# A change to a kernel

A Trainium2 kernel in raw Bass. Each change is traced through the code before it is run; then its result is given, and at the end why.

## The inputs

The reference program's inputs, by name, type and shape:

~~~text
x: float32 [2, 2048, 512]
ctx_1024: float32 [2, 77, 512]
mask_BxSxS2_ik1: int32 [2, 2048, 77]
L0_xattn_gamma: float32 [512]
L0_xattn_beta: float32 [512]
L0_ffn_qw: float32 [512, 512]
L0_ffn_qb: float32 [512]
L0_ffn_kw: float32 [512, 128]
L0_ffn_kb: float32 [128]
L0_ffn_vw: float32 [512, 128]
L0_ffn_vb: float32 [128]
L0_ffn_ow: float32 [512, 512]
L0_ffn_ob: float32 [512]
L0_ffn_gate_w: float32 [512, 8]
L0_ffn_w1: float32 [8, 512, 1024]
L0_ffn_w2: float32 [8, 1024, 512]
L0_ffn_norm1_w: float32 [512]
L0_ffn_norm2_w: float32 [512]
~~~

## The kernel

This version passes the check below. Parts that the changes do not touch are left out, as marked.

~~~python
from contextlib import ExitStack
import concourse.bass as bass
from concourse import mybir
F32 = mybir.dt.float32
F32R = mybir.dt.float32r
I32 = mybir.dt.int32
U32 = mybir.dt.uint32
ALU = mybir.AluOpType
ACT = mybir.ActivationFunctionType
AXX = mybir.AxisListType.X
P = 128
B, S, D = 2, 2048, 512
# ... lines 13 to 15 left out
H, KV, HD = 16, 4, 32
G = H // KV
CH = 512
TT = CH // P
NC = N // CH
# ... lines 21 to 23 left out
TOKEN, EXPERTS, WEIGHTS, DX = D, D + 1, D + 3, D + 16
# ... lines 25 to 49 left out
def f32(ap):
    return ap.bitcast(F32)
def mm3(nc, out, ah, al, bh, bl, start, stop):
    nc.tensor.matmul(out, ah, bh, start=start, stop=False)
    nc.tensor.matmul(out, ah, bl, start=False, stop=False)
    return nc.tensor.matmul(out, al, bh, start=False, stop=stop)
# ... lines 56 to 62 left out
def phase_project(nc, x, ctx, mask, gamma, beta, qw, qb, kw, kb, vw, vb, ob, x1_d, y_d, qh_d, ql_d, kh_d, kl_d, v_d, lead):
# ... lines 64 to 66 left out
    with Scope(nc, "p1") as s:
# ... lines 68 to 123 left out
        prT_made, o_mm, att_made, rinv_made = (s.sem(n) for n in ("prT_made", "o_mm", "att_made", "rinv_made"))
# ... lines 125 to 244 left out
        def _(act):
# ... lines 246 to 255 left out
            nc.scalar.activation(ctx_t[:, 0, :, :], ps_t[:, 0, 0:DK * P].rearrange("p (k n) -> p k n", k=DK)[:, :, 0:CT], ACT.Copy).then_inc(ctx_t_made, 1)
            act.wait_ge(ctx_tr, 2)
            nc.scalar.activation(ctx_t[:, 1, :, :], ps_t[:, 1, 0:DK * P].rearrange("p (k n) -> p k n", k=DK)[:, :, 0:CT], ACT.Copy).then_inc(ctx_t_made, 1)
            def queries_out(c, first=False):
                for k in range(DK):
# ... lines 261 to 263 left out
                    nc.scalar.activation(qT[:, k, :], ps_t[:, k % 2, :], ACT.Copy).then_inc(qT_made, 1)
# ... lines 265 to 272 left out
            def probabilities_out(c, first=False):
# ... lines 274 to 276 left out
                nc.scalar.activation(prT[:], ps_pt[0:CT, :], ACT.Copy).then_inc(prT_made, 1)
            def attention_out(c, ts, first=False):
                if not first:
                    act.wait_ge(x1_made, TT * c)
                for t in ts:
                    act.wait_ge(o_mm, TT * c + t + 1)
                    nc.scalar.activation(att[:, t, :], ps_o[:, t % 2, :], ACT.Copy).then_inc(att_made, 1)
            def y_high(c, ks, first=False):
                if not first:
                    act.wait_ge(pj_mm, NM * c)
                for k in ks:
                    act.wait_ge(y_tr, DK * c + k + 1)
                    nc.scalar.activation(yTh[:, k, :], ps_t[:, k % 2, :], ACT.Copy).then_inc(yh_made, 1)
            def high(c, n, first=False):
                m = STEPS[n]
                if m == VALUES:
                    return
                if not first and m in (0, 2, KEYS):
                    act.wait_ge({0: qa_st, 2: qb_st, KEYS: k_st}[m], 32 * c)
                act.wait_ge(pj_mm, NM * c + n + 1)
                nc.scalar.activation(hi[:, m, :], ps_pj[:, n % 2, :], ACT.Identity, bias=b_col[:, m:m + 1]).then_inc(hi_made, 1)
            def values_out(c, first=False):
# ... lines 299 to 301 left out
                nc.scalar.activation(val[:], ps_pt[:].rearrange("p (t n) -> p t n", t=TT), ACT.Copy).then_inc(val_made, 1)
# ... lines 303 to 327 left out
            for k in range(DK):
                nc.scalar.activation(w_hi[:, k, :], w_raw[:, k, :], ACT.Copy).then_inc(wh_made, 1)
# ... lines 330 to 338 left out
        def _(dve):
# ... lines 340 to 348 left out
            def head_statistics(c, first=False):
# ... lines 350 to 357 left out
                nc.vector.tensor_scalar(pen[:], MK[:, c % 2], 0, NEG, ALU.is_equal, ALU.mult).then_inc(pen_made, 1)
            def head_normalise(c, first=False):
# ... lines 360 to 363 left out
                for t in range(TT):
                    nc.vector.tensor_scalar(qn[:, t, :], X[:, c % 2, t, :], mv[:, 0, t, 0:1], rstd[:, 0, t:t + 1],
                                            ALU.subtract, ALU.mult).then_inc(qn_made, 1)
            def softmax(c, first=False):
# ... lines 368 to 371 left out
                nc.vector.scalar_tensor_tensor(lg[:], ps_lg[:, :, 0:CT], float(D) ** -0.5, pen[:], ALU.mult, ALU.add).then_inc(lg_made, 1)
# ... lines 373 to 375 left out
                nc.vector.tensor_scalar(nmx[:], mx[:], -1.0, None, ALU.mult).then_inc(nmx_made, 1)
            def attention_statistics(c):
# ... lines 378 to 382 left out
                nc.vector.tensor_tensor(vr[:], mv[:, 1, :, 1], rinv[:], ALU.mult).then_inc(vr1, 1)
                dve.wait_ge(vr1, 2 * c + 1)
                nc.vector.tensor_tensor(vr[:], vr[:], rinv[:], ALU.mult).then_inc(vr1, 1)
            def attention_scaled(c):
                dve.wait_ge(rs[1], c + 1)
                nc.vector.tensor_tensor(s2[:], rstd[:, 1, :], rinv[:], ALU.mult).then_inc(s2_made, 1)
                for t in range(TT):
                    nc.vector.scalar_tensor_tensor(att[:, t, :], att[:, t, :], mv[:, 1, t, 0:1], gamma_row[:],
                                                   ALU.subtract, ALU.mult).then_inc(att_n, 1)
            def attention_added(c, first=False):
# ... lines 393 to 397 left out
                for t in range(TT):
                    dve.wait_ge(att_n, TT * c + t + 1)
                    nc.vector.scalar_tensor_tensor(x1[:, t, :], att[:, t, :], s2[:, t:t + 1], xb[:, t, :],
                                                   ALU.mult, ALU.add).then_inc(x1_made, 1)
            def y_normalise(c, first=False):
# ... lines 403 to 407 left out
                for t in range(TT):
                    nc.vector.tensor_scalar(y[:, t, :], x1[:, t, :], mv[:, 2, t, 0:1], rstd[:, 2, t:t + 1],
                                            ALU.subtract, ALU.mult).then_inc(y_made, 1)
            def second_low(c, first=False):
                for k in range(DK):
                    dve.wait_ge(yh_made, DK * c + k + 1)
                    nc.vector.tensor_tensor(yTl[:, k, :], ps_t[:, k % 2, :], f32(yTh[:, k, :]), ALU.subtract).then_inc(yl_made, 1)
            def projected(c, n, first=False):
                m = STEPS[n]
                if m == VALUES:
                    dve.wait_ge(pj_mm, NM * c + n + 1)
                    if not first:
                        dve.wait_ge(v_tr, c)
                    nc.vector.tensor_scalar(vT[:], ps_pj[:, n % 2, :], b_col[:, m:m + 1], None, ALU.add).then_inc(pj_out, 1)
                else:
                    if not first and m in (0, 2, KEYS):
                        dve.wait_ge({0: qa_st, 2: qb_st, KEYS: k_st}[m], 32 * c)
                    dve.wait_ge(hi_made, (NM - 1) * c + min(n, 4) + 1)
                    nc.vector.scalar_tensor_tensor(lo[:, m, :], ps_pj[:, n % 2, :], b_col[:, m:m + 1], f32(hi[:, m, :]),
                                                   ALU.add, ALU.subtract).then_inc(pj_out, 1)
# ... lines 428 to 464 left out
            for k in range(DK):
                dve.wait_ge(wh_made, k + 1)
                nc.vector.tensor_tensor(w_lo[:, k, :], w_raw[:, k, :], f32(w_hi[:, k, :]), ALU.subtract).then_inc(wl_made, 1)
# ... lines 468 to 475 left out
            for n in range(NM):
                projected(NC - 1, n)
                lead_maxima(f"last{n}")
        @block.tensor
        def _(pe):
# ... lines 481 to 506 left out
            def batch(c):
                return slice(c // CB, c // CB + 1)
# ... lines 509 to 517 left out
            def attention(c, ts, first=False):
                pe.wait_ge(prT_made, c + 1)
                for t in ts:
                    if not first or t >= 2:
                        pe.wait_ge(att_made, TT * c + t - 1)
                    nc.tensor.matmul(ps_o[:, t % 2, :], prT[:, t * P:(t + 1) * P], ctx_n[:, batch(c), :].rearrange("p a n -> p (a n)"),
                                     start=True, stop=True).then_inc(o_mm, 1)
            def project(c, n, first=False):
# ... lines 526 to 529 left out
                cols = slice(STEPS[n] * P, (STEPS[n] + 1) * P)
                for k in range(DK):
                    last = mm3(nc, ps_pj[:, n % 2, :], w_hi[:, k, cols], w_lo[:, k, cols], yTh[:, k, :], yTl[:, k, :],
# ... lines 533 to 540 left out
            def lead_scores(part):
                for a in lead_blocks(part):
                    if a == 0:
                        pe.wait_ge(q0_in, 96)
                        pe.wait_ge(att_made, TT * NC)
# ... lines 546 to 592 left out
def phase_attend(nc, y_d, qh_d, ql_d, kh_d, kl_d, v_d, ow, norm1, gate_w, src_d, xe_d, kept, w1, w2):
# ... lines 594 to 601 left out
    INVERT_AT, ATT_AT, LOW_AT = {4: (0,), 5: (1,), 6: (2,), 7: (3,)}, 8, 9
    SQUARES_AT = {(0, 12): 0, (0, 14): 1, (1, 0): 2, (1, 2): 3}
    POWER_AT, NORM_AT, SCALE_AT = (1, 2), {(1, 1): (0, 1), (1, 3): (2, 3)}, {(1, 8): (0, 1), (1, 9): (2, 3)}
    WEIGH_AT, RANK_AT, FINISH_AT = (2, 2), (2, 5), (2, 8)
    EXP_AT, INVERT_1_AT, INVERT_2_AT, SUM_AT = 1, 3, 7, 12
    SENDS = {(3, 1): 0, (3, 3): 1, (3, 5): 2, (3, 7): 3}
    LATE_SENDS = {(0, 1): 4, (0, 3): 5, (0, 5): 6, (0, 7): 7}
    AK, BK, PK = 3, 3, 7
    QK = 3
    NA = G * TT * (S // CH)
# ... lines 612 to 617 stand in the diff
    ZR = 4
    NZ = E * CAP // (P * ZR)
    A_AT = [sum(o.count("A") for o in BASE[:kt]) for kt in range(KT + 1)]
    EARLY = NA - A_AT[TURN]
    assert A_AT[KT] == NA and all("M" not in o for o in BASE[:TURN])
    NS = len(GROUPS)
    assert D_LATE == 1 and min(GROUPS[-1]) >= KT - V_LATE
    ADDS = sorted((tiles[k], n, k) for n, tiles in enumerate(GROUPS) for k in range(1, len(tiles)))
    MULTI = [n for n, tiles in enumerate(GROUPS) if len(tiles) > 1]
    GROUP_OF = {t: n for n, tiles in enumerate(GROUPS) for t in tiles}
# ... lines 628 to 647 left out
    SLOTS = {"first": slots(True, False), "mid": slots(False, False), "last": slots(False, True)}
    START = NA - LED + EARLY + 1
    BASE_1 = START + len(SLOTS["first"])
    PER_CHUNK = len(SLOTS["mid"])
    TAIL = BASE_1 + PER_CHUNK * (NC - 2) + len(SLOTS["last"])
# ... lines 653 to 656 left out
    def slot_of(c, g, kt, pos):
# ... lines 658 to 661 left out
        return count, count % AK
    def last_slot(c, what):
        g, kt, pos = [(g, kt, pos) for g in range(KV) for kt in range(KT) for pos, x in enumerate(ORDER[g][kt]) if x == what][-1]
        return slot_of(c, g, kt, pos)[0] + 1
    with Scope(nc, "p2") as s:
# ... lines 667 to 669 left out
        before = s.sb("before", [P, P])
        ow_hi = s.sb("ow_hi", [P, KV, D], F32R)
        ow_lo = s.sb("ow_lo", [P, KV, D], F32R)
# ... lines 673 to 683 left out
        pvs = s.sb("pvs", [P, CH])
        at_hi = s.sb("at_hi", [P, KV, CH], F32R)
        at_lo = s.sb("at_lo", [P, KV, CH], F32R)
        SR = s.sb("SR", [P, 2, TT, DX])
# ... lines 688 to 712 left out
        ps_a = s.ps("ps_a", [P, AK, CH])
        ps_b = s.ps("ps_b", [P, BK, CH])
        ps_pv = s.ps("ps_pv", [P, CH])
        ps_den = s.ps("ps_den", [P, CH])
# ... lines 717 to 721 left out
        a_mm, a_read, mxv_made, mh_made, ml_made = (s.sem(n) for n in ("a_mm", "a_read", "mxv_made", "mh_made", "ml_made"))
        sc_mm, ex_made, add_made, pv_mm, den_mm = (s.sem(n) for n in ("sc_mm", "ex_made", "add_made", "pv_mm", "den_mm"))
        pvs_made, att_made, ath_made, atl_made = (s.sem(n) for n in ("pvs_made", "att_made", "ath_made", "atl_made"))
        y_in, ss_made, sv_made, rstd_made, normed, sr_made = (s.sem(n) for n in ("y_in", "ss_made", "sv_made", "rstd_made", "normed", "sr_made"))
        lgt_made, fold_made, route, sel_made, exp_made, inv_made, placed, summed = (s.sem(n) for n in ("lgt_made", "fold_made", "route", "sel_made", "exp_made", "inv_made", "placed", "summed"))
        src_st, sent, numbered = (s.sem(n) for n in ("src_st", "sent", "numbered"))
        gate_sem = kept.gate_sem
        dve_const, ones_made, inverted = s.sem("dve_const"), s.sem("ones_made"), s.sem("inverted")
# ... lines 730 to 737 left out
        def _(sp):
# ... lines 739 to 744 left out
            def load(c, g):
# ... lines 746 to 749 left out
                heads = slice(G * HD * g, G * HD * (g + 1))
                for part, src in ((0, qh_d), (1, qh_d), (2, ql_d)):
                    sp.dma_start(f32(QS[unit(c, g) % QK][32 * part:32 * part + 32, :, :]),
                                 src[bass.ds(c, 1), heads, :].rearrange("a (j d) q -> d (a j) q", d=HD)).then_inc(q_in[g], 16)
                if c % CB == 0:
                    if c > 0:
                        hold(sc_mm, NSC * (unit(c, g) - KV + 1))
                        hold(pv_mm, KT * (unit(c, g) - KV + 1))
                    for part, src in ((0, kh_d), (1, kl_d), (2, kh_d)):
                        sp.dma_start(f32(KS[g][32 * part:32 * part + 32, :]).rearrange("d (n q) -> d n q", n=CB),
                                     src[bass.ds(row, CB), HD * g:HD * (g + 1), :].rearrange("n d q -> d n q")).then_inc(q_in[g], 16)
                    load_values(row, g)
            def load_y(c):
# ... lines 763 to 769 left out
                sp.dma_start(SR[:, c % 2, :, 0:D], y_d[bass.ds(c, 1)].rearrange("a (t p) d -> p (a t) d", p=P)).then_inc(y_in, 16)
# ... lines 771 to 774 left out
            def store_src(c):
                hold(sr_made, TT * c + TT)
                sp.dma_start(src_d[c].rearrange("(t p) d -> p t d", p=P), SR[:, c % 2, :, 0:D]).then_inc(src_st, 16)
# ... lines 778 to 804 left out
            sp.dma_start(src_d[NC].rearrange("(t p) d -> p t d", p=P), SR[:, 0, :, 0:D]).then_inc(zero_st, 16)
# ... lines 806 to 814 left out
            for sem in (src_st, y_in):
# ... lines 816 to 819 left out
        def _(pool):
# ... lines 821 to 824 left out
            nc.gpsimd.memset(SR[:, 1, :, D:DX], 0.0).then_inc(const_made, 1)
# ... lines 826 to 838 left out
            nc.gpsimd.tensor_tensor(fold[:], ident[:, 0:E], ident[:, 32:32 + E], ALU.add).then_inc(fold_made, 1)
            for k in range(2, DK):
                pool.wait_ge(fold_made, k - 1)
                nc.gpsimd.tensor_tensor(fold[:], fold[:], ident[:, 32 * k:32 * k + E], ALU.add).then_inc(fold_made, 1)
            nc.gpsimd.memset(SR[:, 0], 0.0).then_inc(zero_made, 1)
            pool.wait_ge(zero_made, 1)
            nc.gpsimd.memset(SR[:, 0, :, EXPERTS:EXPERTS + 2], -1.0).then_inc(zero_made, 1)
            pool.wait_ge(zero_made, 2)
            nc.gpsimd.tensor_copy(SR[:, 0, :, TOKEN], number[:, 1, :]).then_inc(zero_made, 1)
            pool.wait_ge(const_in, 48)
            def add(u, n, first):
                tile, group, k = ADDS[n]
                buf = MULTI.index(group) % 2
                if k == 1:
# ... lines 853 to 857 left out
                    pool.wait_ge(ex_made, NSC * u + G * (tile + 1))
                    nc.gpsimd.tensor_tensor(PP[:, buf, :, :], PR[:, tile_at(u, tile - 1), :, :], PR[:, tile_at(u, tile), :, :], ALU.add).then_inc(add_made, 1)
                else:
                    pool.wait_ge(ex_made, NSC * u + G * (tile + 1))
                    pool.wait_ge(add_made, len(ADDS) * u + n)
                    nc.gpsimd.tensor_tensor(PP[:, buf, :, :], PP[:, buf, :, :], PR[:, tile_at(u, tile), :, :], ALU.add).then_inc(add_made, 1)
            def norm_power(c):
                pool.wait_ge(ss_made, TT * c + TT)
                gate(pool)
                nc.gpsimd.tensor_scalar(sv[:], ss[:], 1.0 / D, RMS_EPS, ALU.mult, ALU.add).then_inc(sv_made, 1)
                pool.wait_ge(sv_made, c + 1)
                nc.gpsimd.tensor_tensor(sr_rstd[:], sv[:], half[:], ALU.pow).then_inc(rstd_made, 1)
            def tile_power(t):
                pool.wait_ge(ss_made, TT * (NC - 1) + t + 1)
                gate(pool)
                nc.gpsimd.tensor_scalar(sv[:, t:t + 1], ss[:, t:t + 1], 1.0 / D, RMS_EPS, ALU.mult, ALU.add).then_inc(sv_made, 1)
                pool.wait_ge(sv_made, NC + t)
                nc.gpsimd.tensor_tensor(sr_rstd[:, t:t + 1], sv[:, t:t + 1], half[:, t:t + 1], ALU.pow).then_inc(rstd_made, 1)
            def norm(c, t):
                pool.wait_ge(ss_made, TT * c + t + 1)
                nc.gpsimd.tensor_tensor(SR[:, c % 2, t, 0:D], SR[:, c % 2, t, 0:D], norm_row[:], ALU.mult).then_inc(normed, 1)
            def step(c, k):
                pool.wait_ge(placed, PLACED * c + k)
            def weigh(c):
                pool.wait_ge(inv_made, 2 * c + 1)
                gate(pool)
                nc.gpsimd.tensor_scalar(wsum[:], sigm[:, :, 0], 1e-6, None, ALU.add).then_inc(placed, 1)
                step(c, 1)
                nc.gpsimd.tensor_tensor(wsum[:], wsum[:], sigm[:, :, 1], ALU.add).then_inc(placed, 1)
            def rank(c, read):
                pool.wait_ge(a_read, read)
                gate(pool)
                nc.gpsimd.tensor_copy(base[:, 0, :], base[:, TT, :]).then_inc(placed, 1)
                for t in range(TT):
                    step(c, 3 + t)
                    nc.gpsimd.tensor_tensor(base[:, t + 1, :], base[:, t, :], rk[:, 1, t, :], ALU.add).then_inc(placed, 1)
                step(c, 7)
                nc.gpsimd.tensor_tensor(prefix[:], rk[:, 0, :, :], base[:, 0:TT, :], ALU.add).then_inc(placed, 1)
                step(c, 8)
                gate(pool)
                nc.gpsimd.tensor_scalar(room[:], prefix[:], float(CAP), None, ALU.is_lt).then_inc(placed, 1)
                step(c, 9)
                nc.gpsimd.tensor_tensor(prefix[:], prefix[:], per_expert(ecap[:]), ALU.add).then_inc(placed, 1)
                step(c, 10)
                for m, of in enumerate((prefix, room)):
                    nc.gpsimd.tensor_tensor(prod[:, m, :, :, :], oh[:], of[:].rearrange("p (a t) e -> p a t e", a=1).broadcast_to((P, 2, TT, E)), ALU.mult).then_inc(placed, 1)
            def finish(c):
# ... lines 905 to 909 left out
                nc.gpsimd.tensor_tensor(wt[:], sigm[:].rearrange("p t k -> p k t"), ok, ALU.mult).then_inc(placed, 1)
                nc.gpsimd.tensor_scalar(far[:], ok, -2.0 * E * CAP, 2.0 * E * CAP, ALU.mult, ALU.add).then_inc(placed, 1)
                nc.gpsimd.tensor_scalar(SR[:, c % 2, :, TOKEN], token[:], float(CH * c), None, ALU.add).then_inc(placed, 1)
                step(c, 13)
                nc.gpsimd.tensor_tensor(SR[:, c % 2, :, WEIGHTS:WEIGHTS + 2].rearrange("p t k -> p k t"), wt[:],
                                        wsum[:].rearrange("p (a t) -> p a t", a=1).broadcast_to((P, 2, TT)), ALU.mult).then_inc(placed, 1)
                step(c, 14)
                nc.gpsimd.tensor_tensor(place[:], slot, far[:], ALU.add).then_inc(placed, 1)
                step(c, 17)
                gate(pool)
                nc.gpsimd.tensor_copy(places[:], place[:]).then_inc(placed, 1)
            def send(c, ns):
                pool.wait_ge(placed, PLACED * (c + 1))
                gate(pool)
                for n in ns:
                    k, t = n // TT, n % TT
                    nc.gpsimd.indirect_dma_start(
                        out=xe_d, out_offset=bass.IndirectOffsetOnAxis(ap=places[:, k, t:t + 1].bitcast(U32), axis=0),
                        in_=SR[:, c % 2, t, :], in_offset=None, bounds_check=E * CAP - 1, oob_is_err=False).then_inc(sent, 16)
            def body(c, first=False, last=False):
                for g in range(KV):
                    for n in range(len(ADDS)):
                        if last and g == KV - 1 and ADDS[n][1] == NS - 1:
                            continue
                        add(unit(c, g), n, first and g == 0)
# ... lines 935 to 958 left out
            rank(NC - 1, TAIL + 2 * TT + 3)
# ... lines 960 to 962 left out
        def _(act):
            ow_raw = PR[:, PK - 1, :, :]
            act.wait_ge(const_in, 48)
            for g in range(KV):
                nc.scalar.activation(ow_hi[:, g, :], ow_raw[:, g, :], ACT.Copy).then_inc(owh_made, 1)
            def exp(c, g, kt, j, first):
# ... lines 969 to 977 left out
                        else:
                            act.wait_ge(den_mm, NS * at + GROUP_OF[old] + 1)
                n = NSC * u + G * kt + j
                act.wait_ge(sc_mm, n + 1)
                nc.scalar.activation(PR[:, tile_at(u, kt), j, :], ps_b[:, n % BK, :], ACT.Exp, scale=SCALE).then_inc(ex_made, 1)
            def values_out(u, first=False):
                act.wait_ge(pv_mm, KT * u)
                if not first:
                    act.wait_ge(att_made, u - 1)
                nc.scalar.activation(pvs[:], ps_pv[:], ACT.Copy).then_inc(pvs_made, 1)
# ... lines 988 to 993 stand in the diff
                    act.wait_ge(ss_made, TT * c + t)
                nc.scalar.activation(sq[:], SR[:, c % 2, t, 0:D], ACT.Square, accum_out=ss[:, t:t + 1]).then_inc(ss_made, 1)
            def scale(c, t):
                act.wait_ge(rstd_made, c + 1)
                act.wait_ge(normed, TT * c + t + 1)
                nc.scalar.activation(SR[:, c % 2, t, 0:D], SR[:, c % 2, t, 0:D], ACT.Copy, scale=sr_rstd[:, t:t + 1]).then_inc(sr_made, 1)
            def sigmoid_exp(c):
                act.wait_ge(route, ROUTES * c + TT)
                nc.scalar.activation(sigm[:], top[:, :, 0:2], ACT.Exp, scale=-1.0).then_inc(exp_made, 1)
                act.wait_ge(exp_made, 2 * c + 1)
                nc.scalar.activation(sigm[:], sigm[:], ACT.Copy, bias=1.0).then_inc(exp_made, 1)
            def body(c, first=False):
                projected = []
                for g in range(KV):
                    values = KT - V_LATE
                    for kt in range(KT):
                        j = 0
                        for pos, what in enumerate(ORDER[g][kt]):
# ... lines 1012 to 1018 left out
                            if what == "O" and not first:
                                projected.append(slot_of(c, g, kt, pos)[0] + 1)
                        if kt == ATT_AT and not (first and g == 0):
                            high(unit(c, g) - 1, (g - 1) % KV)
                        if (g, kt) in SQUARES_AT and not first:
                            squares(c - 1, SQUARES_AT[g, kt], projected[SQUARES_AT[g, kt]])
                        if (g, kt) in SCALE_AT and not first:
                            for t in SCALE_AT[g, kt]:
                                scale(c - 1, t)
                        if g == 2 and not first and kt == EXP_AT:
                            sigmoid_exp(c - 1)
            body(0, first=True)
            for c in range(1, NC - 1):
# ... lines 1032 to 1039 stand in the diff
            for k in range(DK):
                nc.scalar.activation(kept.w1h[:, k, :], kept.w1_raw[:, k, :], ACT.Copy).then_inc(kept.w1h_made, 1)
        @block.vector
        def _(dve):
            ow_raw = PR[:, PK - 1, :, :]
            nc.vector.memset(gw[:], 0.0).then_inc(dve_const, 1)
            def maximum(u, a, at):
                count, bank = at
                dve.wait_ge(a_mm, count + 1)
                if a == 0 and u > 0:
                    dve.wait_ge(mxv_made, u)
                nc.vector.reduce_max(mxp[:, a // (S // CH), a % (S // CH):a % (S // CH) + 1], ps_a[:, bank, :], AXX).then_inc(a_read, 1)
                if a == NA - 1:
                    dve.wait_ge(a_read, count + 1)
                    nc.vector.reduce_max(mxv[:].rearrange("p t j -> p (t j)"), mxp[:], AXX).then_inc(mxv_made, 1)
            def maxima_split(u, at, first=False):
                count, bank = at
                dve.wait_ge(a_mm, count + 1)
                if not first:
                    dve.wait_ge(m_in, 32 * u)
                nc.vector.tensor_scalar(mh[:], ps_a[0:G, bank, :], -1.0, None, ALU.mult).then_inc(mh_made, 1)
                dve.wait_ge(mh_made, u + 1)
                nc.vector.scalar_tensor_tensor(ml[:], ps_a[0:G, bank, :], -1.0, f32(mh[:]), ALU.mult, ALU.subtract).then_inc(ml_made, 1)
                dve.wait_ge(ml_made, u + 1)
                dve.sem_inc(a_read, 1)
            def invert(u, part):
                if part == 0:
                    dve.wait_ge(den_mm, NS * (u + 1))
                cols = slice(part * P, (part + 1) * P)
                nc.vector.reciprocal(ps_den[:, cols], ps_den[:, cols]).then_inc(inverted, 1)
            def attend(u):
                dve.wait_ge(inverted, TT * u + TT)
                dve.wait_ge(pvs_made, u + 1)
                nc.vector.tensor_tensor(ps_den[:], pvs[:], ps_den[:], ALU.mult).then_inc(att_made, 1)
            def low(u, g):
                dve.wait_ge(att_made, u + 1)
                dve.wait_ge(ath_made, u + 1)
                nc.vector.tensor_tensor(at_lo[:, g, :], ps_den[:], f32(at_hi[:, g, :]), ALU.subtract).then_inc(atl_made, 1)
            def project_out(c, t, at):
                count, bank = at
                dve.wait_ge(a_mm, count + 1)
# ... lines 1081 to 1086 stand in the diff
                                               ALU.mult, ALU.mult).then_inc(sr_made, 1)
            def rows_out(c, t, at):
                count, bank = at
                dve.wait_ge(a_mm, count + 1)
                nc.vector.tensor_copy(srT[:, t, :, :], ps_a[:, bank, :].rearrange("p (k n) -> p k n", k=DK)).then_inc(a_read, 1)
            def quarters_out(c, at):
                count, bank = at
                dve.wait_ge(a_mm, count + 1)
                nc.vector.tensor_copy(sq[:], ps_a[:, bank, :]).then_inc(a_read, 1)
            def choose(c, at):
                count, bank = at
                dve.wait_ge(a_mm, count + 1)
                if c > 0:
                    dve.wait_ge(placed, PLACED * c)
                nc.vector.tensor_scalar(lgt[:], ps_a[:, bank, 0:TT * E].rearrange("p (t e) -> p t e", t=TT), 17.5, None, ALU.min).then_inc(lgt_made, 1)
# ... lines 1102 to 1110 left out
                topf = ps_a[:, bank, TT * E:TT * E + 2 * TT].rearrange("p (t k) -> p t k", t=TT)
                first = ps_a[:, bank, 2 * TT * E:3 * TT * E].rearrange("p (t e) -> p t e", t=TT)
# ... lines 1113 to 1116 left out
                nc.vector.tensor_copy(SR[:, c % 2, :, EXPERTS:EXPERTS + 2], topf).then_inc(route, 1)
                dve.wait_ge(route, ROUTES * c + 2 * TT + 3)
                nc.vector.tensor_tensor(sel[:], first, oh[:, 1, :, :], ALU.add).then_inc(sel_made, 1)
                nc.vector.tensor_copy(oh[:, 0, :, :], first).then_inc(a_read, 1)
# ... lines 1121 to 1123 left out
            def invert_sums(c):
                dve.wait_ge(placed, PLACED * c + 2)
                nc.vector.reciprocal(wsum[:], wsum[:]).then_inc(inv_made, 1)
            def ranks_out(c, at):
                count, bank = at
                dve.wait_ge(a_mm, count + 1)
                nc.vector.tensor_copy(rk[:], ps_a[:, bank, 0:2 * TT * E].rearrange("p (m t e) -> p m t e", m=2, t=TT)).then_inc(a_read, 1)
            def sum_chosen(c):
                dve.wait_ge(placed, PLACED * c + 12)
                nc.vector.reduce_sum(chosen[:].rearrange("p m k t -> p (m k t)"), prod[:].rearrange("p m k t e -> p (m k t) e"), AXX).then_inc(summed, 1)
            def split_out_weight(g):
                dve.wait_ge(owh_made, g + 1)
                nc.vector.tensor_tensor(ow_lo[:, g, :], ow_raw[:, g, :], f32(ow_hi[:, g, :]), ALU.subtract).then_inc(owl_made, 1)
            def body(c, first=False, last=False):
                tile = {"O": 0, "R": 0}
                for g in range(KV):
                    u = unit(c, g)
                    for kt in range(KT):
# ... lines 1142 to 1144 left out
                        for pos, what in enumerate(ORDER[g][kt]):
# ... lines 1146 to 1155 left out
                            elif what == "O":
                                project_out(c - 1, tile["O"], at)
                                tile["O"] += 1
                            elif what == "R":
                                rows_out(c - 1, tile["R"], at)
# ... lines 1161 to 1167 left out
                        if not (first and g == 0):
                            for part in INVERT_AT.get(kt, ()):
                                invert(u - 1, part)
                            if kt == ATT_AT:
                                attend(u - 1)
                            if kt == LOW_AT:
                                low(u - 1, (g - 1) % KV)
# ... lines 1175 to 1180 left out
                                sum_chosen(c - 1)
            for a in range(LED, NA):
                maximum(0, a, (a - LED, (a - LED) % AK))
            for a in range(EARLY):
                if a == M_AFTER:
                    maxima_split(0, (early_slot(a) - 1, (early_slot(a) - 1) % AK), first=True)
                maximum(1, a, (early_slot(a), early_slot(a) % AK))
            dve.wait_ge(dve_const, 1)
            dve.wait_ge(const_made, 5 + 2 * E)
            body(0, first=True)
# ... lines 1191 to 1206 stand in the diff
            invert_sigmoids(NC - 1)
# ... lines 1208 to 1213 stand in the diff
        @block.tensor
        def _(pe):
            def take(at):
                count, bank = at
                if count >= AK:
                    pe.wait_ge(a_read, count - (AK - 1))
                return bank
            def score_maxima(u, a, at):
                t, j, kb = a // (G * CB), a // CB % G, a % CB
                bank = take(at)
                nc.tensor.matmul(ps_a[:, bank, :], QS[u % QK][0:96, j, t * P:(t + 1) * P], KS[u % KV][0:96, kb * CH:(kb + 1) * CH],
                                 start=True, stop=True).then_inc(a_mm, 1)
            def maxima_transposed(u, at):
                bank = take(at)
                pe.wait_ge(mxv_made, u + 1)
                for t in range(TT):
                    last = nc.tensor.transpose(ps_a[0:G, bank, t * P:(t + 1) * P], mxv[:, t, :], ident[:])
                last.then_inc(a_mm, 1)
            def scores(c, g, kt, j):
                n = NSC * unit(c, g) + G * kt + j
                if n >= BK:
                    pe.wait_ge(ex_made, n - BK + 1)
                nc.tensor.matmul(ps_b[:, n % BK, :], KS[g][:, kt * P:(kt + 1) * P], QS[unit(c, g) % QK][:, j, :],
# ... lines 1237 to 1239 left out
            def values(u, g, kt):
                pe.wait_ge(ex_made, NSC * u + G * (kt + 1))
# ... lines 1242 to 1245 left out
            def denominators(u, n):
# ... lines 1247 to 1250 left out
                else:
                    pe.wait_ge(ex_made, NSC * u + G * (tiles[0] + 1))
                    src = PR[:, tile_at(u, tiles[0]), :, :]
                for j in range(G):
                    last = nc.tensor.matmul(ps_den[HD * j:HD * (j + 1), :], ones[:, 0:HD], src[:, j, :],
                                            start=(n == 0), stop=(n == NS - 1))
                last.then_inc(den_mm, 1)
            def tile_denominators(u, kt):
                for j in range(G):
                    last = nc.tensor.matmul(ps_den[HD * j:HD * (j + 1), :], ones[:, 0:HD], PR[:, tile_at(u, kt), j, :], start=False, stop=(kt == KT - 1))
                if kt == KT - 1:
                    last.then_inc(den_mm, 1)
            def project_out(c, t, at):
                bank = take(at)
                if t == 0:
                    pe.wait_ge(atl_made, KV * (c + 1))
                for g in range(KV):
                    toks = slice(t * P, (t + 1) * P)
# ... lines 1269 to 1274 stand in the diff
                for k in range(DK):
                    last = nc.tensor.transpose(ps_a[:, bank, k * P:(k + 1) * P], SR[:, c % 2, t, k * P:(k + 1) * P], ident[:])
                last.then_inc(a_mm, 1)
            def logits(c, at, rows_read):
                bank = take(at)
                pe.wait_ge(a_read, rows_read)
                for k in range(DK):
                    last = nc.tensor.matmul(ps_a[32 * k:32 * (k + 1), bank, :], gw[:, k, :], srT[:, :, k, :], start=True, stop=True)
                last.then_inc(a_mm, 1)
            def logits_summed(c, at, quarters_read):
                bank = take(at)
                pe.wait_ge(a_read, quarters_read)
                for t in range(TT):
                    last = nc.tensor.matmul(ps_a[:, bank, t * E:(t + 1) * E], sq[:, t * P:(t + 1) * P], fold[:], start=True, stop=True)
                last.then_inc(a_mm, 1)
            def ranks(c, at):
                bank = take(at)
                pe.wait_ge(sel_made, c + 1)
                nc.tensor.matmul(ps_a[:, bank, 0:TT * E], before[:], sel[:].rearrange("p t e -> p (t e)"), start=True, stop=True)
                nc.tensor.matmul(ps_a[:, bank, TT * E:2 * TT * E], ones[:], sel[:].rearrange("p t e -> p (t e)"), start=True, stop=True).then_inc(a_mm, 1)
            def body(c, first=False, last=False):
                tile = {"O": 0, "R": 0}
                for g in range(KV):
                    u = unit(c, g)
                    values_at, sums_at = KT - V_LATE, NS - D_LATE
                    for kt in range(KT):
                        i, j = 0, 0
                        for pos, what in enumerate(ORDER[g][kt]):
# ... lines 1303 to 1316 left out
                            elif what == "V":
# ... lines 1318 to 1320 left out
                                else:
                                    if values_at == KT:
                                        pe.wait_ge(v_in[g], 16 * (c // CB) + 16)
                                        if not (first and g == 0):
                                            pe.wait_ge(pvs_made, u)
                                    values(u, g, values_at - KT)
                                values_at += 1
                            elif what == "D":
# ... lines 1329 to 1331 left out
                                else:
                                    if sums_at == NS and not (first and g == 0):
                                        pe.wait_ge(atl_made, u)
# ... lines 1335 to 1339 left out
                                maxima_transposed(u + 1, at)
                            elif what == "O":
                                project_out(c - 1, tile["O"], at)
                                tile["O"] += 1
                            elif what == "R":
                                rows_transposed(c - 1, tile["R"], at)
                                tile["R"] += 1
                            elif what == "L":
                                logits(c - 1, at, last_slot(c, "R"))
                            elif what == "N":
# ... lines 1350 to 1355 stand in the diff
            for a in range(EARLY):
                if a == M_AFTER:
                    pe.wait_ge(ident_made, 2)
                    maxima_transposed(0, (early_slot(a) - 1, (early_slot(a) - 1) % AK))
                score_maxima(1, a, (early_slot(a), early_slot(a) % AK))
            pe.wait_ge(const_made, 5 + 2 * E)
            pe.wait_ge(dve_const, 1)
            pe.wait_ge(ones_made, KV)
            pe.wait_ge(fold_made, DK - 1)
            body(0, first=True)
            pe.wait_ge(owl_made, KV)
            for c in range(1, NC - 1):
                body(c)
            body(NC - 1, last=True)
            for kt in range(KT - V_LATE, KT):
# ... lines 1371 to 1378 stand in the diff
            logits_summed(NC - 1, (TAIL + 2 * TT + 1, (TAIL + 2 * TT + 1) % AK), TAIL + 2 * TT + 1)
            ranks(NC - 1, (TAIL + 2 * TT + 2, (TAIL + 2 * TT + 2) % AK))
def phase_experts(nc, xe_d, w1, w2, kept, src_rows, x1_d, norm2, norm_row, norm_in, load_rows):
    TILES = [3, 3, 2, 2]
    NB = len(TILES)
    WB = max(TILES)
    FK = F // P
    BETWEEN = {3: (0, 1), 5: (2, 3)}
    W2_SPLIT = {0: (0, 1), 1: (2, 3), 2: (4, 5), 4: (6, 7)}
    HB, META = 3, 4
# ... lines 1389 to 1391 left out
    with Scope(nc, "p3") as s:
# ... lines 1393 to 1467 left out
        def _(pool):
            make_identity(nc, pool, ident, ident_made)
            def add_rows(e, b, t):
# ... lines 1471 to 1475 left out
                nc.gpsimd.indirect_dma_start(out=src_rows, out_offset=bass.IndirectOffsetOnAxis(ap=token[:, b, t:t + 1].bitcast(U32), axis=0),
                                             in_=YE[:, n % 2, :], in_offset=None, compute_op=ALU.add).then_inc(y_added[n % 2], 16)
# ... lines 1478 to 1483 left out
        def _(act):
            def split_w1(e):
# ... lines 1486 to 1488 left out
                for k in range(DK):
                    nc.scalar.activation(w1h[:, k, :], w1_raw[:, k, :], ACT.Copy).then_inc(w1h_made, 1)
            def split_w2(e, ks):
# ... lines 1492 to 1495 left out
                for k in ks:
                    nc.scalar.activation(w2h[:, k, :], w2_raw[:, k, :], ACT.Copy).then_inc(w2h_made, 1)
            def rows_high(e, b, ks, first=False):
                n = TILES[b] * P
                m = NB * e + b
                for k in ks:
# ... lines 1502 to 1504 left out
                    nc.scalar.activation(xTh[:, b % 2, k, 0:n], ps_t[:, k % 2, 0:n], ACT.Copy).then_inc(xh_made, 1)
            def hidden(e, b, first=False, with_w2=False, last=False):
                n = TILES[b] * P
                m = NB * e + b
                for f in range(FK):
# ... lines 1510 to 1516 left out
                    nc.scalar.activation(hh[:, b % 2, f, 0:n], hf[:, f % 2, 0:n], ACT.Copy).then_inc(hh_made, 1)
# ... lines 1518 to 1535 left out
        def _(dve):
            def split_w1(e):
                for k in range(DK):
                    dve.wait_ge(w1h_made, DK * e + k + 1)
                    nc.vector.tensor_tensor(w1l[:, k, :], w1_raw[:, k, :], f32(w1h[:, k, :]), ALU.subtract).then_inc(w1l_made, 1)
            def split_w2(e, ks):
                for k in ks:
                    dve.wait_ge(w2h_made, FK * e + k + 1)
                    nc.vector.tensor_tensor(w2l[:, k, :], w2_raw[:, k, :], f32(w2h[:, k, :]), ALU.subtract).then_inc(w2l_made, 1)
            def meta(e, b):
# ... lines 1546 to 1552 left out
                for k in range(2):
                    nc.vector.scalar_tensor_tensor(share[:, b, k, 0:n], rows[:, :, EXPERTS + k], float(e), rows[:, :, WEIGHTS + k],
                                                   ALU.is_equal, ALU.mult).then_inc(meta_made, 1)
                dve.wait_ge(meta_made, META * m + 3)
                nc.vector.tensor_tensor(weight[:, b, 0:n], share[:, b, 0, 0:n], share[:, b, 1, 0:n], ALU.add).then_inc(meta_made, 1)
            def rows_low(e, b, ks):
# ... lines 1559 to 1562 left out
                for k in ks:
                    dve.wait_ge(xh_made, DK * m + k + 1)
                    nc.vector.tensor_tensor(xTl[:, b % 2, k, 0:n], ps_t[:, k % 2, 0:n], f32(xTh[:, b % 2, k, 0:n]), ALU.subtract).then_inc(xl_made, 1)
            def hidden_low(e, b, with_w2=False, last=False):
                n = TILES[b] * P
                m = NB * e + b
                for f in range(FK):
                    dve.wait_ge(hh_made, FK * m + f + 1)
                    nc.vector.tensor_tensor(hl[:, b % 2, f, 0:n], hf[:, f % 2, 0:n], f32(hh[:, b % 2, f, 0:n]), ALU.subtract).then_inc(hl_made, 1)
# ... lines 1572 to 1575 left out
            def rows_out(e, b):
                for t in range(TILES[b]):
                    n = FIRST[b] + t
                    dve.wait_ge(y_mm, NT * e + n + 1)
                    if NT * e + n >= 2:
                        dve.wait_ge(y_added[n % 2], 16 * ((NT * e + n) // 2))
                    dve.wait_ge(meta_made, META * (NB * e + b + 1))
                    nc.vector.tensor_scalar(YE[:, n % 2, :], ps_y[:, n % 2, :], weight[:, b, t:t + 1], None, ALU.mult).then_inc(y_out, 1)
# ... lines 1584 to 1600 left out
        def _(pe):
# ... lines 1602 to 1627 left out
            def down(e, b, first=False):
# ... lines 1629 to 1632 left out
                for t in range(TILES[b]):
# ... lines 1634 to 1636 left out
                    toks = slice(t * P, (t + 1) * P)
# ... lines 1638 to 1678 left out
def phase_combine(nc, kept, norm_row, SR, sr_in, out):
    STORES = PIECES[:-1] + [(NC - 1, 0, 2), (NC - 1, 2, 2)]
    NB = 4
    with Scope(nc, "p4") as s:
# ... lines 1683 to 1695 left out
        def _(sp):
            for c, t, n in STORES:
                sp.wait_ge(even_made, (TT * c + t + n) // 2)
                sp.wait_ge(odd_made, (TT * c + t + n) // 2)
                sp.dma_start(piece(out[c], t, n), SR[:, c, t:t + n, :]).then_inc(out_st, 16)
            sp.wait_ge(out_st, 16 * len(STORES))
        @block.gpsimd
        def _(pool):
            nc.gpsimd.memset(half[:], -0.5).then_inc(half_made, 1)
            pool.wait_ge(half_made, 1)
            def power(i):
                c, t, n = PIECES[i]
                pool.wait_ge(ss_made, TT * c + t + n)
                nc.gpsimd.tensor_scalar(sv[:, c, t:t + n], ss[:, c, t:t + n], 1.0 / D, RMS_EPS, ALU.mult, ALU.add).then_inc(sv_made, 1)
                pool.wait_ge(sv_made, i + 1)
                nc.gpsimd.tensor_tensor(rstd[:, c, t:t + n], sv[:, c, t:t + n], half[:, 0:n], ALU.pow).then_inc(rs_made, 1)
            def add_odd(i):
                c, first, n = PIECES[i]
                pool.wait_ge(kept.x1_in[2 * c // NC], 8 * NC)
                for t in range(first + 1, first + n, 2):
                    pool.wait_ge(n_made, TT * c + t + 1)
                    nc.gpsimd.tensor_tensor(SR[:, c, t, :], SR[:, c, t, :], kept.x1(c)[:, t, :], ALU.add).then_inc(odd_made, 1)
# ... lines 1718 to 1723 left out
        def _(act):
            nc.scalar.activation(norm_ps[:], norm_row[:], ACT.Copy).then_inc(norm_made, 1)
            for i, (c, first, n) in enumerate(PIECES):
                act.wait_ge(sr_in[i], 16)
                for t in range(first, first + n):
                    if c + t > 0:
                        act.wait_ge(ss_made, TT * c + t)
                    nc.scalar.activation(sq[:], SR[:, c, t, :], ACT.Square, accum_out=ss[:, c, t:t + 1]).then_inc(ss_made, 1)
        @block.vector
        def _(dve):
            dve.wait_ge(norm_made, 1)
            for i, (c, first, n) in enumerate(PIECES):
                dve.wait_ge(rs_made, i + 1)
                for t in range(first, first + n):
# ... lines 1738 to 1740 left out
                    nc.vector.scalar_tensor_tensor(ps_n[:, even % NB, :] if t % 2 == 0 else SR[:, c, t, :], SR[:, c, t, :], rstd[:, c, t:t + 1], norm_ps[:],
                                                   ALU.mult, ALU.mult).then_inc(n_made, 1)
# ... lines 1743 to 1746 left out
def build_layer(nc, x, ctx_1024, mask, gamma, beta, qw, qb, kw, kb, vw, vb, ow, ob, gate_w, w1, w2, norm1, norm2, out):
# ... lines 1748 to 1758 left out
    with Scope(nc, "home") as h:
# ... lines 1760 to 1764 left out
        with Scope(nc, "kept") as s:
# ... lines 1766 to 1768 left out
            with Scope(nc, "last") as r:
                SR = r.sb("SR", [P, NC, TT, D])
# ... lines 1771 to 1791 left out
~~~

## The check

Each version is built for the chip and then run in the instruction-level simulator with its race detector on. The run must end, and the outputs must be finite and agree with the reference within bounds. A version can fail by a data race, a semaphore race, a deadlock, NaN or inf, wrong values, a read of memory that it has not written, or a refusal by the build. The simulator fills memory that was never written with NaN and refuses most reads of bytes that still belong to an earlier tile.

## Change 1, to the kernel above

~~~diff
--- before.py
+++ after.py
@@ -612,6 +612,7 @@
     NSC = G * KT
     NU = KV * NC
     LED = 27
+    BEGIN_AT = {10: 0, 11: 1, 13: 2}
     M_AFTER = 4
     SCALE = float(HD) ** -0.5
     ROUTES, PLACED = 12, 18
@@ -988,6 +989,10 @@
             def high(u, g):
                 act.wait_ge(att_made, u + 1)
                 nc.scalar.activation(at_hi[:, g, :], ps_den[:], ACT.Copy).then_inc(ath_made, 1)
+            def high_part(t):
+                toks = slice(t * P, (t + 1) * P)
+                act.wait_ge(att_made, NU + t)
+                nc.scalar.activation(at_hi[:, KV - 1, toks], pvs[:, toks], ACT.Copy).then_inc(ath_made, 1)
             def squares(c, t, projected):
                 act.wait_ge(a_read, projected)
                 if t > 0:
@@ -1032,8 +1037,12 @@
                 body(c)
             body(NC - 1)
             values_out(NU)
-            high(NU - 1, KV - 1)
-            for t in range(TT):
+            high_part(0)
+            high_part(1)
+            high_part(2)
+            squares(NC - 1, 0, TAIL + 1)
+            high_part(3)
+            for t in range(1, TT):
                 squares(NC - 1, t, TAIL + t + 1)
             sigmoid_exp(NC - 1)
             act.wait_ge(kept.w1_in, 16)
@@ -1081,6 +1090,22 @@
                 if t == 0:
                     dve.wait_ge(y_in, 16 * c + 16)
                 nc.vector.tensor_tensor(SR[:, c % 2, t, 0:D], ps_a[:, bank, :], SR[:, c % 2, t, 0:D], ALU.add).then_inc(a_read, 1)
+            def attend_part(t):
+                toks = slice(t * P, (t + 1) * P)
+                dve.wait_ge(inverted, TT * (NU - 1) + t + 1)
+                dve.wait_ge(pvs_made, NU)
+                nc.vector.tensor_tensor(pvs[:, toks], pvs[:, toks], ps_den[:, toks], ALU.mult).then_inc(att_made, 1)
+            def low_part(t):
+                toks = slice(t * P, (t + 1) * P)
+                dve.wait_ge(att_made, NU + t)
+                dve.wait_ge(ath_made, NU + t)
+                nc.vector.tensor_tensor(at_lo[:, KV - 1, toks], pvs[:, toks], f32(at_hi[:, KV - 1, toks]), ALU.subtract).then_inc(atl_made, 1)
+            def projected(t):
+                dve.wait_ge(a_mm, TAIL + t + 1)
+                if t == 0:
+                    dve.wait_ge(y_in, 16 * NC)
+                nc.vector.tensor_tensor(SR[:, (NC - 1) % 2, t, 0:D], ps_a[:, (TAIL + t) % AK, :] if t < AK else ps_b[:, 0, :],
+                                        SR[:, (NC - 1) % 2, t, 0:D], ALU.add).then_inc(a_read, 1)
             def normalise(c, t):
                 dve.wait_ge(rstd_made, c + t + 1)
                 nc.vector.scalar_tensor_tensor(SR[:, c % 2, t, 0:D], SR[:, c % 2, t, 0:D], sr_rstd[:, t:t + 1], norm_row[:],
@@ -1191,16 +1216,28 @@
             for c in range(1, NC - 1):
                 body(c)
             body(NC - 1, last=True)
-            for part in range(TT):
-                invert(NU - 1, part)
-            attend(NU - 1)
-            low(NU - 1, KV - 1)
-            for t in range(TT + 1):
-                if t < TT:
-                    project_out(NC - 1, t, (TAIL + t, (TAIL + t) % AK))
-                if t > 0:
-                    normalise(NC - 1, t - 1)
-            for t in range(TT):
+            invert(NU - 1, 0)
+            attend_part(0)
+            invert(NU - 1, 1)
+            low_part(0)
+            attend_part(1)
+            invert(NU - 1, 2)
+            low_part(1)
+            attend_part(2)
+            projected(0)
+            invert(NU - 1, 3)
+            low_part(2)
+            attend_part(3)
+            projected(1)
+            low_part(3)
+            projected(2)
+            normalise(NC - 1, 0)
+            projected(3)
+            normalise(NC - 1, 1)
+            normalise(NC - 1, 2)
+            rows_out(NC - 1, 0, (TAIL + TT, (TAIL + TT) % AK))
+            normalise(NC - 1, 3)
+            for t in range(1, TT):
                 rows_out(NC - 1, t, (TAIL + TT + t, (TAIL + TT + t) % AK))
             quarters_out(NC - 1, (TAIL + 2 * TT, (TAIL + 2 * TT) % AK))
             choose(NC - 1, (TAIL + 2 * TT + 1, (TAIL + 2 * TT + 1) % AK))
@@ -1208,6 +1245,7 @@
             invert_sums(NC - 1)
             ranks_out(NC - 1, (TAIL + 2 * TT + 2, (TAIL + 2 * TT + 2) % AK))
             sum_chosen(NC - 1)
+            dve.wait_ge(placed, PLACED * NC)
             for k in range(DK):
                 dve.wait_ge(kept.w1h_made, k + 1)
                 nc.vector.tensor_tensor(kept.w1l[:, k, :], kept.w1_raw[:, k, :], f32(kept.w1h[:, k, :]), ALU.subtract).then_inc(kept.w1l_made, 1)
@@ -1269,6 +1307,22 @@
                     last = mm3(nc, ps_a[:, bank, :], at_hi[:, g, toks], at_lo[:, g, toks], ow_hi[:, g, :], ow_lo[:, g, :],
                                g == 0, g == KV - 1)
                 last.then_inc(a_mm, 1)
+            def last_bank(t):
+                return ps_a[:, (TAIL + t) % AK, :] if t < AK else ps_b[:, 0, :]
+            def begin_project(t):
+                if t < AK:
+                    take((TAIL + t, (TAIL + t) % AK))
+                else:
+                    pe.wait_ge(ex_made, NSC * NU)
+                pe.wait_ge(atl_made, NU - 1)
+                toks = slice(t * P, (t + 1) * P)
+                for g in range(KV - 1):
+                    mm3(nc, last_bank(t), at_hi[:, g, toks], at_lo[:, g, toks], ow_hi[:, g, :], ow_lo[:, g, :], g == 0, False)
+            def end_project(t):
+                pe.wait_ge(atl_made, NU + t)
+                toks = slice(t * P, (t + 1) * P)
+                mm3(nc, last_bank(t), at_hi[:, KV - 1, toks], at_lo[:, KV - 1, toks], ow_hi[:, KV - 1, :], ow_lo[:, KV - 1, :],
+                    False, True).then_inc(a_mm, 1)
             def rows_transposed(c, t, at):
                 bank = take(at)
                 pe.wait_ge(sr_made, TT * c + t + 1)
@@ -1350,6 +1404,8 @@
                                 logits_summed(c - 1, at, last_slot(c, "L"))
                             elif what == "K":
                                 ranks(c - 1, at)
+                        if last and g == KV - 1 and kt in BEGIN_AT:
+                            begin_project(BEGIN_AT[kt])
             for a in range(LED, NA):
                 score_maxima(0, a, (a - LED, (a - LED) % AK))
             pe.wait_ge(q_in[1], 96)
@@ -1371,8 +1427,9 @@
                 values(NU - 1, KV - 1, kt)
                 if kt in GROUPS[-1]:
                     tile_denominators(NU - 1, kt)
+            begin_project(TT - 1)
             for t in range(TT):
-                project_out(NC - 1, t, (TAIL + t, (TAIL + t) % AK))
+                end_project(t)
             for t in range(TT):
                 rows_transposed(NC - 1, t, (TAIL + TT + t, (TAIL + TT + t) % AK))
             logits(NC - 1, (TAIL + 2 * TT, (TAIL + 2 * TT) % AK), TAIL + 2 * TT)
~~~

### Trace

1. Hunks in order.
 - Constants: adds `BEGIN_AT = {10: 0, 11: 1, 13: 2}`.
 - ACT: adds `high_part(t)`, 128 columns of `pvs` to `at_hi[:, 3]`, on `att_made`/`ath_made`.
 - ACT tail: three `high_part`, `squares(0)`, `high_part(3)`, then `squares(1..3)`.
 - DVE: adds `attend_part` (`pvs` in place), `low_part`, and `projected(t)` (ps_a banks, or `ps_b[:, 0]` for t=3).
 - DVE tail: interleaved order, `rows_out(0)` before `normalise(3)`.
 - DVE: adds `dve.wait_ge(placed, PLACED * NC)` before the w1 low split.
 - PE: adds `last_bank`, `begin_project`, `end_project`.
 - PE body: calls `begin_project` in the last chunk, g=3.
 - PE tail: `begin_project(3)`, then four `end_project`.

2. Constants. `begin_project(0..2)` falls at kt 10, 11, 13 of g=3, and `begin_project(TT - 1)` follows the tail loop. Each t from 0 to 3 is begun exactly once and before its `end_project`.

3. `high_part`. After unit NU-2, `att_made` and `ath_made` stand at NU-1. `attend_part(t)` raises `att_made` to NU+t, which is what `high_part(t)` waits for, and it then raises `ath_made` to NU+t. `low_part(t)` waits for that same NU+t and raises `atl_made` to NU+t, which `end_project(t)` waits for. For t=0 these are NU, for t=3 NU+3. The counts agree.

4. `pvs` in place. `values_out(NU)` waits for `att_made` NU-1, so `attend(NU-2)` has read the old contents, and it raises `pvs_made` to NU. `attend_part` waits for `pvs_made` NU. Could ACT's read of columns 0:128 collide with `attend_part(1)`? That one writes 128:256, so the bytes are disjoint. `low_part(t)` reads what the same DVE wrote; the Trainium skill (VectorE) warns that program order alone does not make this safe, and `dve.wait_ge(att_made, NU + t)` supplies the wait.

5. `ps_den`. `invert(NU - 1, 0)` waits for `den_mm` NS*NU, whose final increment comes at kt = KT-1 in `tile_denominators`. PE writes that bank no more. `attend_part(t)` waits for `inverted` 4(NU-1)+t+1, exactly its own part. ACT now reads `pvs` in SBUF, so no second engine touches the `ps_den` bank. The DVE operands are one SBUF and one PSUM tensor, which is legal.

6. Old readers of `at_hi[:, 3]` and `at_lo[:, 3]`. These are the previous chunk's projections and, for `at_hi`, DVE's `low` ahead of them. ACT has waited for the corresponding `a_read` in `squares(c-1, ..., projected[...])`, and DVE for `a_mm` in `project_out`. The new writes follow those waits.

7. `projected(t)`. `begin_project` has no increment and `end_project(t)` has one, so `a_mm` goes TAIL to TAIL+t+1, the value that `projected(t)` awaits. `a_read` becomes TAIL+t+1, the value that `squares(NC-1, t, TAIL + t + 1)` awaits. The y load is awaited at 16*NC, equal to the old 16*c+16 at c = NC-1.

8. ps_a banks. `begin_project(0)` takes count TAIL and waits for `a_read` TAIL-2, which covers slot TAIL-3, the bank's last user; t=1 and t=2 wait for TAIL-1 and TAIL. Could a later slot of the last unit still want one of these banks? ORDER and the slot filter are left out. What prints bounds the projection work: `projected[3]` is used at (1, 2), `sigmoid_exp` at g=2 kt=1, and `RANK_AT` is (2, 5), so O, R, L, N and K lie before g=3. A and M in g=3 would serve units from NU on, which do not exist. The three waits therefore cover slots already issued, and DVE serves them before g=3.

9. `ps_b[:, 0]` for t=3. `pe.wait_ge(ex_made, NSC * NU)` means every exp has finished reading ps_b, and no score follows. Each of ps_a's and ps_b's slots is 512 fp32, one whole bank, and 3+3+1+1 = 8 banks. Could another matmul's start clear an open group's written bits? Three open groups sit in three ps_a banks and one in ps_b bank 0, while values and denominators go to `ps_pv` and `ps_den`; the Trainium skill (PSUM) confines the clearing to the bank written. Within a group, only `g == 0` passes start, stop is False for g 0..2, and `end_project` passes False, True. The sum is the same twelve matmuls in the same order.

10. Operands of `begin_project`. `atl_made` NU-1 covers `low` for g 0, 1, 2 of the last chunk, and `low` itself waited for `ath_made`. `owl_made` was awaited before the chunk loop.

11. Could the wait at kt 10 stall for ever? `low(NU-2)` is at DVE kt 9 and `high` at ACT kt 8. The latter needs exps through kt 8, whose scores PE issues before the wait, assuming the unprinted ORDER keeps scores no later than their exp. The unit's first D group already waits for `atl_made` u, the same value NU-1. The inverts need `den_mm` of the preceding unit, issued before that first D. No line here needs PE work after kt 10.

12. Tail order by hand. DVE: invert 0, attend 0, invert 1, low 0 (ACT high 0), attend 1, invert 2, low 1, attend 2, projected 0. PE has `atl_made` NU, so `end_project(0)` runs. ACT passes highs 0, 1, 2 since attend 2 precedes projected 0, then `squares(0)` waits for `a_read` TAIL+1. DVE: invert 3, low 2, attend 3, projected 1 (needs low 1, done), low 3 (needs ACT `high_part(3)`, behind `squares(0)`, whose `a_read` has come). No cycle yet.

13. Continue. projected 2 needs low 2. `normalise(0)` needs `rstd_made` NC from `tile_power(0)`, which needs `squares(0)`. projected 3 needs low 3. `normalise` 1 and 2 need `squares` 1 and 2, with `a_read` TAIL+2 and TAIL+3 already met. `rows_out(0)` needs `rows_transposed(0)`: `take` at count TAIL+4 wants `a_read` TAIL+2, and `sr_made` wants `normalise(0)`. `normalise(3)` needs `squares(3)`, with `a_read` TAIL+4 from projected 3. All are met by earlier instructions.

14. Reused ps_a banks with t=3 moved. rows 0 uses (TAIL+1)%3 after `a_read` TAIL+2; rows 1 uses (TAIL+2)%3 after TAIL+3; rows 2 uses TAIL%3 after TAIL+4, beyond projected 0; rows 3 uses (TAIL+1)%3 after TAIL+5, which is `rows_out(0)`. DVE's fifth tail increment is indeed `rows_out(0)`, so its earlier place does not disturb the count.

15. The `placed` wait. Each chunk gives weigh 2 and rank 10, and `step(c, 17)` before the last copy makes 18. Pool's `finish(NC-1)` needs `sum_chosen`, issued just before the wait. `gate` is left out; no printed line makes it need the w1 low split. Kernel completion can reach PLACED*NC.

16. Nothing found is met as a fault. The riskiest new access is t=3 in `ps_b[:, 0]`, closed by `pe.wait_ge(ex_made, NSC * NU)`; next is the early take of ps_a banks, closed by `take`'s `a_read` waits given step 8. What remains open is the unprinted ORDER, slot filter and `gate`. The forecast is a pass.

Verdict before the run: it passes the check (chance of passing: 87 in 100).

### Result

The version passed the check. It also gave the right result on a Trainium2 chip.

## Why change 1 passed

A near version failed with a data race:

~~~text
PsumBankConflict: PSUM bank conflict (core 0): Activation READ(p2_ps_den) and the earlier DVE WRITE(p2_ps_den) both use PSUM bank 7, partitions 0-31, and nothing orders them: the earlier instruction is DVE instruction #3002 and engine Activation is only synchronized with DVE instructions through #3001.
Prior Instruction I-16147 : DVE Reciprocal out=[dt.float32@p2_ps_den_set+128:[[512, 128], [1, 128]]] in=[dt.float32@p2_ps_den_set+128:[[512, 128], [1, 128]]]  update:S[p2_inverted]++1
[cut]
~~~

From that version to this one:

~~~diff
--- before.py
+++ after.py
@@ -993,5 +993,5 @@
                 toks = slice(t * P, (t + 1) * P)
                 act.wait_ge(att_made, NU + t)
-                nc.scalar.activation(at_hi[:, KV - 1, toks], ps_den[:, toks], ACT.Copy).then_inc(ath_made, 1)
+                nc.scalar.activation(at_hi[:, KV - 1, toks], pvs[:, toks], ACT.Copy).then_inc(ath_made, 1)
             def squares(c, t, projected):
                 act.wait_ge(a_read, projected)
@@ -1095,10 +1095,10 @@
                 dve.wait_ge(inverted, TT * (NU - 1) + t + 1)
                 dve.wait_ge(pvs_made, NU)
-                nc.vector.tensor_tensor(ps_den[:, toks], pvs[:, toks], ps_den[:, toks], ALU.mult).then_inc(att_made, 1)
+                nc.vector.tensor_tensor(pvs[:, toks], pvs[:, toks], ps_den[:, toks], ALU.mult).then_inc(att_made, 1)
             def low_part(t):
                 toks = slice(t * P, (t + 1) * P)
                 dve.wait_ge(att_made, NU + t)
                 dve.wait_ge(ath_made, NU + t)
-                nc.vector.tensor_tensor(at_lo[:, KV - 1, toks], ps_den[:, toks], f32(at_hi[:, KV - 1, toks]), ALU.subtract).then_inc(atl_made, 1)
+                nc.vector.tensor_tensor(at_lo[:, KV - 1, toks], pvs[:, toks], f32(at_hi[:, KV - 1, toks]), ALU.subtract).then_inc(atl_made, 1)
             def projected(t):
                 dve.wait_ge(a_mm, TAIL + t + 1)
~~~

The riskiest place is the bank of `ps_den` in the piecewise tail. DVE runs `invert(NU - 1, 1)`, a write of that bank, right after `attend_part(0)`, and ACT's `high_part(0)` is released by `attend_part(0)` alone, through `act.wait_ge(att_made, NU + t)`. Disjoint columns do not help: the message and the Trainium skill (PSUM) both guard by bank and 32-partition quadrant.

This version puts the product in SBUF: `attend_part` writes `pvs[:, toks]`, and `high_part` and `low_part` read `pvs`. In this tail only DVE then touches `ps_den` once `den_mm` has closed PE's writes. In `pvs`, disjoint column ranges are enough.

The near version kept the product in `ps_den`. Its message names an Activation READ of `p2_ps_den` against a DVE Reciprocal at offset 128, part 1: DVE #3002, with Activation synchronized only through #3001. The ACT instruction is likely `high_part(0)`, and #3001 `attend_part(0)`; the cut message prints neither.

In the passing kernel ACT's `high` also read `ps_den`. All four inverts stood before `attend`, and `low` waits on `ath_made` before DVE touches the bank again. The PSUM page reports such pairs raising an error on trn2; the near version on a chip is not run.

The trace in hindsight. Step 5 decided it: "ACT now reads `pvs` in SBUF, so no second engine touches the `ps_den` bank" is the very point on which the near version failed. Step 4 closed the other half with disjoint `pvs` columns. 

The recount agrees: `att_made` NU to NU+3, `a_read` TAIL+1 to TAIL+5, twelve matmuls per group, and 18 `placed` increments. Steps 8 and 11 rested on the left-out ORDER and slot filter, and step 15 on `gate` and the head of `finish`; the simulator run settles that no deadlock or reported race came from them, and the chip run separately gave the right result.

To carry over. When a whole-bank PSUM stage is split into column parts so that engines overlap, check each part's reader against the other engine's next access to any column of that bank, and not only against the columns it reads.
